# A change to a kernel

A Trainium2 kernel in raw Bass. Each change is traced through the code before it is run; then its result is given, and at the end why.

## The inputs

From the reference program:

~~~python
kernel_name = 'mk_flamingo_gated_d4_seqx_r8_7a48c4'
~~~

The reference program's inputs, by name, type and shape:

~~~text
x: float32 [8, 128, 128]
ctx_1024: float32 [8, 77, 128]
mask_Bx1xS2_ik0: int32 [8, 1, 77]
mask_Bx1xSxS2_ik1: int32 [8, 1, 128, 77]
g_xattn: float32 [4]
g_ffn: float32 [4]
L0_xattn_Wu: float32 [128, 32]
L0_xattn_Wv: float32 [128, 32]
L0_ffn_gate_w: float32 [8, 128]
L0_ffn_wg: float32 [8, 128, 176]
L0_ffn_wu: float32 [8, 128, 176]
L0_ffn_wd: float32 [8, 176, 128]
L0_ffn_swg: float32 [128, 352]
L0_ffn_swu: float32 [128, 352]
L0_ffn_swd: float32 [352, 128]
L1_xattn_Wq: float32 [128, 128]
L1_xattn_bq: float32 [128]
L1_ffn_ln_g: float32 [128]
L1_ffn_ln_b: float32 [128]
L1_ffn_router_w: float32 [128, 8]
L1_ffn_up_W: float32 [8, 128, 512]
L1_ffn_up_b: float32 [8, 512]
L1_ffn_down_W: float32 [8, 512, 128]
L1_ffn_down_b: float32 [8, 128]
L1_ffn_spec0_W: float32 [2, 512, 512]
L1_ffn_spec0_b: float32 [2, 512]
L1_ffn_ln0_g: float32 [2, 512]
L1_ffn_ln0_b: float32 [2, 512]
L1_ffn_spec1a_W: float32 [2, 512, 256]
L1_ffn_spec1a_b: float32 [2, 256]
L1_ffn_spec1b_W: float32 [2, 256, 512]
L1_ffn_spec1b_b: float32 [2, 512]
L1_ffn_ln1_g: float32 [2, 512]
L1_ffn_ln1_b: float32 [2, 512]
L1_ffn_spec2_W: float32 [2, 512, 512]
L1_ffn_spec2_b: float32 [2, 512]
L2_xattn_W: float32 [128, 256]
L2_xattn_b: float32 [128]
L2_ffn_w_gate: float32 [352, 128]
L2_ffn_w_up: float32 [352, 128]
L2_ffn_w_down: float32 [128, 352]
L3_xattn_Wq: float32 [8, 8]
L3_xattn_Wk: float32 [8, 8]
L3_xattn_Wv: float32 [8, 8]
L3_xattn_Wo: float32 [128, 128]
L3_xattn_bo: float32 [128]
L3_ffn_router_w: float32 [128, 8]
L3_ffn_router_b: float32 [8]
L3_ffn_w1: float32 [8, 128, 512]
L3_ffn_b1: float32 [8, 512]
L3_ffn_w2: float32 [8, 512, 128]
L3_ffn_b2: float32 [8, 128]
~~~

## The kernel

This version passes the check below. Parts that the changes do not touch are left out, as marked.

~~~python
import numpy as np
import concourse.bass as bass
from concourse import mybir
from contextlib import ExitStack
B, S, D = 8, 128, 128
T = B * S
KC = 77
NH, DK = 16, 8
R0 = 32
E = 8
HALF = 512
TH = HALF // S
# ... lines 13 to 22 left out
RING = (0, 1, 2, 3, 6, 7)
# ... lines 24 to 30 left out
def plan():
    areas = []
    at = dict(raw=0)
    def area(unit, kind, base, cols, rows=128):
        raw = at["raw"] if at["raw"] + cols <= RAWCOLS else 0
        at["raw"] = raw + cols
        areas.append(dict(unit=unit, kind=kind, base=base, cols=cols, rows=rows, raw=raw, n=len(areas)))
# ... lines 38 to 56 left out
    def piece(kind, layer, e, h, i, **more):
        unit = {0: 0, 1: E0P, 3: E0P + E}[layer] + e
        return dict(kind=kind, layer=layer, e=e, h=h, i=i, unit=unit, **more)
    def strips(unit, kinds=None):
        out = []
        for a in areas:
            if a["unit"] == unit and (kinds is None or a["kind"] in kinds):
                n = -(-a["cols"] // HALF)
                for k in range(n):
                    c0, c1 = a["cols"] * k // n, a["cols"] * (k + 1) // n
                    out.append(dict(kind="split", layer=None, unit=unit, area=a, c0=c0, c1=c1, last=k == n - 1))
# ... lines 68 to 74 stand in the diff
        a = group("gate_up", 0, *x[n], TH) if n < len(x) else []
        b = group("turn0", 0, *x[n - 1], 3, buf=(n - 1) % 4) if 1 <= n <= len(x) else []
# ... lines 77 to 84 stand in the diff
    for e in range(E):
        spec = lambda kind, h, n, **m: group(kind, 1, e, h, n, **m)
# ... lines 87 to 92 left out
            new = strips(E0P + e + 1, ("up", "down"))
# ... lines 94 to 97 left out
        q = []
        if e in (4, 5, 6):
# ... lines 100 to 105 stand in the diff
        elif e % 4 == 1:
            o += weave(spec("spec1a", 0, 2, buf=2, hi="act"), up(e, 1), new[:3])
# ... lines 108 to 112 left out
        elif e % 4 == 2:
            o += weave(spec("spec2", 0, 4, buf=2, hi="act"), up(e, 1), new[:2])
            o += weave(spec("spec2", 1, 4, buf=3, hi="act"), down(e, 0), new[2:], q)
            o += weave(nxt, down(e, 1))
        else:
# ... lines 118 to 134 stand in the diff
            k = s["kind"]
            s["job"] = n["job"]
# ... lines 137 to 149 left out
            elif k in ("up", "spec1a", "spec2", "turn"):
# ... lines 151 to 154 left out
                slot_free.append(n["hid"])
            elif k in ("spec0", "spec1b"):
# ... lines 157 to 166 stand in the diff
        over = [b for b in areas[:a["n"]] if b["raw"] < a["raw"] + a["cols"] and a["raw"] < b["raw"] + b["cols"]]
        a["after_strip"] = max([b["ready"] for b in over], default=0)
    return before, order, readers, slot_free, areas
def program(nc, a, out):
# ... lines 171 to 173 left out
    BEFORE, ORDER, READERS, SLOT_FREE, AREAS = plan()
    NRING = len(RING)
    LAST0, LAST1, LAST3 = ORDER[0][-1], ORDER[1][-1], ORDER[3][-1]
    def group(ring, g):
        return ring[:, (g % 3) * GH * KC:(g % 3 + 1) * GH * KC]
    def area_source(r):
        u, kind = r["unit"], r["kind"]
# ... lines 181 to 188 left out
        layer, e = (1, u - E0P) if u < E0P + E else (3, u - E0P - E)
# ... lines 190 to 196 left out
    def area_loads(r):
        if r["unit"] >= E0P and r["kind"] == "inner" and (r["unit"] - E0P) % 4 == 1:
            g = (r["unit"] - E0P) // 4
            return [(0, 4 * F2, a["L1_ffn_spec1a_W"][g].rearrange("(c p) f -> p c f", p=128)),
                    (4 * F2, 2 * F1, a["L1_ffn_spec1b_W"][g].rearrange("(c p) f -> p c f", p=128))]
# ... lines 202 to 210 stand in the diff
            return ctx.enter_context(nc.sbuf_tensor(name, shape, dt))
        def sem(name):
            return ctx.enter_context(nc.semaphore(name))
        X = sb("X", [128, B, D])
        XN = sb("XN", [128, B, D])
        XT = sb("XT", [128, T])
        XTh = sb("XTh", [128, T], fp32r)
        XTl = sb("XTl", [128, T], fp32r)
        ctx_at = nc.sbuf_base
# ... lines 220 to 222 left out
        RAW = sb("RAW", [128, RAWCOLS])
# ... lines 224 to 232 left out
            return nc.alloc_sbuf_tensor_at(name, shape, fp32, offset=hidden_at + i * hidden_bytes)
        G = sb("G", [128, 4, HALF])
# ... lines 235 to 241 stand in the diff
        ATT = over("ATT", 0, [128, 8 * HALF])
# ... lines 243 to 248 left out
        ON = ATT2[:, 2048:3072]
        TMP = ATT3[:, 0:D]
# ... lines 251 to 262 left out
        ident = sb("ident", [128, 128])
        identb = sb("identb", [128, 128], bf16)
# ... lines 265 to 279 left out
        LG1 = sb("LG1", [128, 4 * 4])
# ... lines 281 to 287 stand in the diff
        W2S = [sb("W2S0", [128, I2]), sb("W2S1", [128, I2])]
# ... lines 289 to 292 left out
        BO3 = sb("BO3", [1, D])
# ... lines 294 to 300 stand in the diff
        ANY = sb("ANY", [128, B])
# ... lines 302 to 307 left out
        MX = sb("MX", [128, NH])
# ... lines 309 to 316 stand in the diff
        in_w2 = sem("in_w2")
        mask1_in, mask3_in = sem("mask1_in"), sem("mask3_in")
        loaded = [sem(f"loaded{r['n']}") for r in AREAS]
        pool_const, pool_step = sem("pool_const"), sem("pool_step")
        dve_step, act_step = sem("dve_step"), sem("act_step")
        const_copied = sem("const_copied")
# ... lines 323 to 329 left out
        v1_ready, k3_full, k3_ready, v3_full, v3_ready = (sem("v1_ready"), sem("k3_full"), sem("k3_ready"),
                                                          sem("v3_full"), sem("v3_ready"))
        bd3_ready = sem("bd3_ready")
        bdk_ready, s_full, sub_done, exp_done = sem("bdk_ready"), sem("s_full"), sem("sub_done"), sem("exp_done")
        pt_full, pt_act, pt_dve, o_full, o_done = sem("pt_full"), sem("pt_act"), sem("pt_dve"), sem("o_full"), sem("o_done")
        ont_full, ont_ready, wo_full = sem("ont_full"), sem("ont_ready"), sem("wo_full")
# ... lines 336 to 344 stand in the diff
        tvar_ready, trstd_ready, norm_done = sem("tvar_ready"), sem("trstd_ready"), sem("norm_done")
        wq_ready, wq_full, wq_copied, xq_ready = sem("wq_ready"), sem("wq_full"), sem("wq_copied"), sem("xq_ready")
        f2_up, f2_silu, f2_q, f2_t, f2_tc, f2_down = (sem("f2_up"), sem("f2_silu"), sem("f2_q"), sem("f2_t"),
                                                      sem("f2_tc"), sem("f2_down"))
        f2_used = sem("f2_used")
        row_ready = sem("row_ready")
        stored = sem("stored")
# ... lines 352 to 362 left out
        def weights(r, c0, c1, rows=None):
            rows = r["rows"] if rows is None else rows
            return WH[0:rows, r["base"] + c0:r["base"] + c1], WL[0:rows, r["base"] + c0:r["base"] + c1]
        SMALL = [
# ... lines 367 to 371 left out
            (RW1[:, :], a["L1_ffn_router_w"]), (UB1[:, :], a["L1_up_b_cols"]),
# ... lines 373 to 382 stand in the diff
            SMALL.append((ROW[p:p + 1, 2 * F1:4 * F1], a["L1_spec1b_b_row"]))
# ... lines 384 to 392 left out
        def _(sp):
# ... lines 394 to 397 left out
            for r in AREAS:
                if r["after_strip"]:
                    sp.wait_ge(lo_done, r["after_strip"])
                for c, n, src in area_loads(r):
                    dst = RAW[0:r["rows"], r["raw"] + c:r["raw"] + c + n]
                    if len(src.shape) == 3:
                        dst = dst.rearrange("p (c n) -> p c n", c=src.shape[1])
                    sp.dma_start(dst, src).then_inc(loaded[r["n"]], 16)
                if r["unit"] == E0P and r["kind"] == "up":
                    for dst, src in LAYER2:
                        sp.dma_start(dst, src).then_inc(in_w2, 16)
                if r["unit"] == E0P + E + 1 and r["kind"] == "down":
# ... lines 410 to 418 stand in the diff
            def step(ins):
                steps[0] += 1
                ins.then_inc(pool_step, 1)
                pool.wait_ge(pool_step, steps[0])
            g = nc.gpsimd
            step(g.memset(ident[:, :], 0.0))
            g.affine_select(out=ident[:, :], in_=ident[:, :], compare_op=ALU.not_equal, fill=1.0, base=0,
                            pattern=[[-1, 128]], channel_multiplier=1).then_inc(pool_const, 1)
# ... lines 427 to 429 left out
            step(g.affine_select(out=HM[:, :], in_=HM[:, :], compare_op=ALU.is_ge, fill=0.0, base=0,
                                 pattern=[[-DK, NH]], channel_multiplier=1))
            g.affine_select(out=HM[:, :], in_=HM[:, :], compare_op=ALU.is_ge, fill=0.0, base=DK - 1,
                            pattern=[[DK, NH]], channel_multiplier=-1).then_inc(pool_const, 1)
# ... lines 434 to 441 left out
            def low_part(s):
# ... lines 443 to 445 left out
                g.tensor_tensor(lo, RAW[0:r["rows"], r["raw"] + s["c0"]:r["raw"] + s["c1"]], hi.bitcast(fp32),
                                ALU.subtract).then_inc(lo_done, 1)
            def mixture(layer):
                for s in ORDER[layer]:
                    if s["kind"] == "split":
                        low_part(s)
                    elif s["kind"] in ("spec0", "spec1b"):
# ... lines 453 to 458 stand in the diff
            def head_keys(layer, kt):
                first = 0 if layer == 1 else B
                for b in range(first, first + B):
# ... lines 462 to 465 left out
                    g.tensor_tensor(BDK[:, b % 2, :].rearrange("p (h k) -> p h k", h=NH),
# ... lines 467 to 472 stand in the diff
            g.tensor_copy(V1[:, :, :].rearrange("k b (h d) -> k b h d", h=NH)[:, :, :, 0:DK],
# ... lines 474 to 492 left out
        def _(act):
# ... lines 494 to 496 left out
            def copy(o, i):
                return s.activation(o, i, ACT.Copy)
            def turned(k, split=False, affine=False):
                for h in range(2):
# ... lines 501 to 503 left out
                    for d in dsts:
                        if affine:
                            last = s.activation(d, PS[6 + h][:, :], ACT.Identity, scale=LNG[:, 0:1], bias=LNG[:, 1:2])
# ... lines 507 to 527 stand in the diff
                    elif kind == "turn0":
                        act.wait_ge(ring_full, j + 1)
                        rows = 128 if i < 2 else 2 * I0 - 256
                        copy(HID[s_["buf"]][0][0:rows, i * HALF:(i + 1) * HALF], bank[0:rows, :]).then_inc(act_high, 1)
                    else:
                        act.wait_ge(ring_full, j + 1)
                        k = s_["g"]
                        if k >= 4:
                            act.wait_ge(split_done, SLOT_FREE[k - 4])
                        scale = 1.0
                        if layer == 3:
                            func, bias = ACT.Relu, FB3[:, 4 * e + i:4 * e + i + 1]
                        elif kind == "up":
                            func, bias = ACT.Gelu, UB1[:, 4 * e + i:4 * e + i + 1]
                        elif kind == "spec1a":
                            func, bias = ACT.Gelu, SB1[:, 2 * (e // 4) + i:2 * (e // 4) + i + 1]
                        elif kind == "spec2":
                            func, bias = ACT.Gelu, SB1[:, 4 + 4 * (e // 4) + i:5 + 4 * (e // 4) + i]
                        else:
                            at = 8 * (e % 4) + 4 * (e // 4) + i
                            func = ACT.Gelu if e % 4 == 0 else ACT.Identity
                            scale, bias = LG1[:, at:at + 1], LB1[:, at:at + 1]
                        last = s.activation(G[:, k % 4, :], bank[:, :], func, bias=bias, scale=scale)
                        if s_["hi"] == "act":
                            last = s.activation(HID[s_["buf"]][0][:, i * HALF:(i + 1) * HALF], bank[:, :], func,
                                                bias=bias, scale=scale)
                        last.then_inc(act_freed, 1)
# ... lines 555 to 576 left out
            for i in range(2):
                act.wait_ge(a0_up, i + 3)
                copy(VP0[:, i * 4 * KC:(i + 1) * 4 * KC], PS[2 + i][0:R0, 0:4 * KC]).then_inc(a0_upc, 1)
            for i in range(2):
                act.wait_ge(a0_sub, i + 1)
                c = slice(i * 4 * KC, (i + 1) * 4 * KC)
                s.activation(PB[:, c], SUB[:, c], ACT.Exp, scale=float(R0) ** -0.5).then_inc(a0_exp, 1)
# ... lines 584 to 595 stand in the diff
            turned(2)
            for i in range(2):
                act.wait_ge(q_full, i + 1)
# ... lines 599 to 606 stand in the diff
            copy(W2Q[:, I2:2 * I2], PS[1][:, 0:I2])
# ... lines 608 to 634 left out
            for i in range(2):
# ... lines 636 to 643 stand in the diff
            steps = [0]
            def step(ins):
                steps[0] += 1
                ins.then_inc(dve_step, 1)
            def settle():
                dve.wait_ge(dve_step, steps[0])
            def now(ins):
                step(ins)
                settle()
            def tg(i):
                return TG[:, i:i + 1]
            def norm(n, src, dst):
# ... lines 656 to 684 left out
            def route(n, layer):
                rt = lambda i: RT[:, i, :]
                rt3 = lambda i: RT[:, i, :].rearrange("p (t e) -> p t e", e=E)
                rev = REV[:, :, :].rearrange("p t e -> p (t e)")
                dve.wait_ge(v1_ready, 1)
                dve.wait_ge(logit_full, n + 1)
                lg = PS[4][:, 0:B * E]
                if layer == 3:
                    now(v.tensor_tensor(rt3(9), lg.rearrange("p (t e) -> p t e", e=E),
                                        RB3[:, :].rearrange("p (o e) -> p o e", o=1).to_broadcast([128, B, E]), ALU.add))
                else:
                    now(v.tensor_copy(rt(9), lg))
                now(v.tensor_reduce(RM[:, 0, :], rt3(9), AX.X, ALU.max))
                v.tensor_tensor(rt3(0), rt3(9), per_token(RM, 0), ALU.subtract).then_inc(dif_ready, 1)
                dve.wait_ge(gate_exp, n + 1)
                if layer == 3:
                    scores, prob = 9, 1
                else:
                    now(v.tensor_reduce(RM[:, 1, :], rt3(1), AX.X, ALU.add))
                    now(v.reciprocal(RM[:, 2, :], RM[:, 1, :]))
                    now(v.tensor_tensor(rt3(2), rt3(1), per_token(RM, 2), ALU.mult))
                    scores = prob = 2
                for pick in range(2):
                    now(v.tensor_reduce(RM[:, 0, :], rt3(scores), AX.X, ALU.max))
                    now(v.tensor_tensor(rt3(3), rt3(scores), per_token(RM, 0), ALU.is_equal))
                    now(v.tensor_tensor(rt(4), rt(3), rev, ALU.mult))
                    now(v.tensor_reduce(RM[:, 0, :], rt3(4), AX.X, ALU.max))
                    now(v.tensor_tensor(rt3(5 + pick), rt3(4), per_token(RM, 0), ALU.is_equal))
                    if pick == 0:
                        now(v.scalar_tensor_tensor(rt(7), rt(5), -1.0e30, rt(scores), ALU.mult, ALU.add))
                        scores = 7
                now(v.tensor_tensor(rt(8), rt(5), rt(6), ALU.add))
                now(v.tensor_tensor(rt(8), rt(8), rt(prob), ALU.mult))
                now(v.tensor_reduce(RM[:, 0, :], rt3(8), AX.X, ALU.add))
                if layer == 0:
# ... lines 720 to 729 stand in the diff
                    dve.wait_ge(ring_full, s["job"] + 1)
                    now(v.bn_stats(ST[:, i, :], bank[:, :]))
                    now(v.bn_aggr(MV[:, i, :], ST[:, i, :]))
                    v.tensor_scalar(VE[:, i:i + 1], MV[:, i, 1:2], EPS, None, ALU.add).then_inc(tvar_ready, 1)
                def tile_scale(s):
                    i = TH * s["h"] + s["i"]
                    bank = PS[RING[s["job"] % NRING]]
                    dve.wait_ge(trstd_ready, s["norm"])
                    v.tensor_scalar(SN[:, s["h"], s["i"] * F1:(s["i"] + 1) * F1], bank[:, :], MV[:, i, 0:1],
                                    RSTD[:, i:i + 1], ALU.subtract, ALU.mult).then_inc(dve_freed, 1)
                for s in ORDER[layer]:
# ... lines 741 to 748 stand in the diff
                        bank = PS[RING[(j + 1) % NRING]]
                        k = s["dve"] - 1
                        dve.wait_ge(act_freed, s["act"])
                        dve.wait_ge(ring_full, j + 2)
# ... lines 753 to 759 stand in the diff
                        last.then_inc(dve_freed, 1)
                    elif kind == "turn0":
                        bank = PS[RING[j % NRING]]
                        rows = 128 if i < 2 else 2 * I0 - 256
                        hi, lo = (m[0:rows, i * HALF:(i + 1) * HALF] for m in HID[s["buf"]])
                        dve.wait_ge(act_high, s["hid"])
                        v.tensor_tensor(lo, bank[0:rows, :], hi.bitcast(fp32), ALU.subtract).then_inc(split_done, 1)
                    elif kind in ("up", "spec1a", "spec2", "turn"):
# ... lines 768 to 772 left out
                        v.tensor_tensor(lo, full, hi.bitcast(fp32), ALU.subtract).then_inc(split_done, 1)
                    elif kind in ("spec0", "spec1b"):
                        tile_stats(s)
                        late = [s]
                        if i == TH - 1:
# ... lines 778 to 799 stand in the diff
                    return PS[g % 3][:, 0:GH * KC].rearrange("p (h k) -> p h k", h=GH)
                def peak(g):
                    dve.wait_ge(s_full, g + 1)
                    v.tensor_reduce(MX[:, (g % 4) * GH:(g % 4 + 1) * GH], bank(g), AX.X, ALU.max).then_inc(max_done, 1)
# ... lines 804 to 905 left out
            for i in range(2):
                dve.wait_ge(a0_o, i + 1)
                for t in range(TH):
                    b = TH * i + t
                    step(v.scalar_tensor_tensor(X[:, b, :], PS[i][:, t * D:(t + 1) * D], RC[:, b:b + 1], X[:, b, :],
                                                ALU.mult, ALU.add))
# ... lines 912 to 923 stand in the diff
            norm(3, X, XN)
            dve.wait_ge(xn_ready, 4 * B)
            norm(4, XN, XM)
# ... lines 927 to 934 stand in the diff
            v.tensor_scalar(CSB.rearrange("p (b s) -> p b s", b=B),
                            CS[:, :].rearrange("p (b o) -> p b o", o=1).to_broadcast([128, B, S]), 1.0 / KC, None,
                            ALU.mult).then_inc(csb_ready, 1)
            for h in range(2):
                dve.wait_ge(a2_full, h + 1)
                xh = X[:, TH * h:TH * h + TH, :].rearrange("p b d -> p (b d)")
# ... lines 941 to 969 left out
            for h in range(2):
                dve.wait_ge(wo_full, h + 1)
                xh = X[:, TH * h:TH * h + TH, :].rearrange("p b d -> p (b d)")
# ... lines 973 to 980 stand in the diff
            def mm(o, l, r, start=True, stop=True):
                return t_.matmul(o, l, r, start=start, stop=stop)
            def mm3(o, l, r, start, stop):
                mm(o, l[0], r[0], start, False)
                mm(o, l[0], r[1], False, False)
                return mm(o, l[1], r[0], False, stop)
            def turn(k, src, ready):
# ... lines 988 to 1001 left out
            def ring(j):
                if j >= NRING:
                    pe.wait_ge(*reader(j - NRING))
                return PS[RING[j % NRING]]
# ... lines 1006 to 1012 stand in the diff
                    def cols(pair, c0, n, p=128):
                        return tuple(m[0:p, c0:c0 + n] for m in pair)
# ... lines 1015 to 1026 left out
                    elif kind == "turn0":
# ... lines 1028 to 1032 left out
                        for t in range(TH):
                            at = t * 2 * I0 + i * 128
                            last = t_.transpose(o[0:rows, t * S:(t + 1) * S], SN[:, h, at:at + rows], ident[:, :])
# ... lines 1036 to 1044 stand in the diff
                        ins = mm3(PS[4 + h][:, :], w, cols(HID[s["buf"]], i * HALF, HALF, rows), first, last)
                        if last:
                            ins.then_inc(y0_full, 1)
                    elif kind == "up":
                        w = weights(use("up"), i * 128, (i + 1) * 128)
                        pe.wait_ge(xtl_ready, first_xtl + 2)
                        mm3(ring(j)[:, :], w, x, True, True).then_inc(ring_full, 1)
# ... lines 1052 to 1061 stand in the diff
                    elif kind in ("spec0", "spec1b"):
                        r = use("inner")
                        if kind == "spec0":
                            src, buf, nf, at, row = "up", h, 4, 0, e // 4
# ... lines 1066 to 1076 stand in the diff
                    elif kind == "turn":
                        if i == 0:
                            pe.wait_ge(dve_freed, max(m["dve"] for m in ORDER[1] if m["kind"] in ("spec0", "spec1b")
                                                      and m["e"] == e and m["h"] == h))
                        o = ring(j)
                        for t in range(TH):
# ... lines 1083 to 1121 stand in the diff
                    b, t = g // NG, g // NG - first
                    if g % NG == 0:
# ... lines 1124 to 1186 left out
                    last.then_inc(a0_o, 1)
            turn(1, *normed(1, XN))
# ... lines 1189 to 1199 stand in the diff
                mm(PS[i][:, :], WQ1[:, :], XT[:, i * HALF:(i + 1) * HALF]).then_inc(q_full, 1)
            pe.wait_ge(v1_ready, 1)
            pe.wait_ge(q_ready, 2)
            attention(0, MB1)
# ... lines 1204 to 1209 stand in the diff
            for t in range(B):
                if t % TH == 0:
# ... lines 1212 to 1281 left out
                    last.then_inc(wo_full, 1)
# ... lines 1283 to 1288 stand in the diff
def layouts(x):
    c = np.ascontiguousarray
# ... lines 1291 to 1299 stand in the diff
    r["L1_bq_col"] = c(x["L1_xattn_bq"].reshape(128, 1))
# ... lines 1301 to 1308 left out
    r["L2_b_row"] = c(x["L2_xattn_b"].reshape(1, -1))
# ... lines 1310 to 1315 stand in the diff
    import concourse.bacc as bacc
# ... lines 1317 to 1326 left out
~~~

## The check

Each version is built for the chip and then run in the instruction-level simulator with its race detector on. The run must end, and the outputs must be finite and agree with the reference within bounds. A version can fail by a data race, a semaphore race, a deadlock, NaN or inf, wrong values, a read of memory that it has not written, or a refusal by the build. The simulator fills memory that was never written with NaN and refuses most reads of bytes that still belong to an earlier tile. The race detector takes semaphore waits and drains, with what follows from them, as order. Queue order serves between TensorE's matmuls and transposes, except in the row-tile case below; on another engine it does not order a compute instruction's write after an earlier compute instruction's read, whatever the distance. It also counts as data races, when nothing orders them, two engines on one PSUM bank and 32-partition quadrant, reads included; two matmuls from different row tiles of one tiling mode into one bank and quadrant; and two Pool instructions in which different Q7 cores both read or both write the same 16 partitions, the cores being counted from each operand's start partition. A wait on an engine's compute instruction covers its earlier compute instructions. Most reads of SBUF or PSUM bytes last written under another tensor's name are refused, padding included.

## Change 1, to the kernel above

~~~diff
--- before.py
+++ after.py
@@ -68,7 +68,7 @@
         return out
     def group(kind, layer, e, h, n, **more):
         return [piece(kind, layer, e, h, i, **more) for i in range(n)]
-    order = {0: [], 1: [], 3: []}
+    order = {0: [dict(kind="route")], 1: [], 3: []}
     before = {0: strips(0) + strips(1), 1: strips(E0P), 3: strips(E0P + E) + strips(E0P + E + 1)}
     x = [(p, h) for p in range(E0P) for h in range(2)]
     for n in range(len(x) + 2):
@@ -77,8 +77,12 @@
         c = group("down0", 0, *x[n - 2], 3, buf=(n - 2) % 4) if n >= 2 else []
         more = strips(n // 2 + 2) if n % 2 == 0 and n // 2 + 2 < E0P else []
         order[0] += weave(a, b, c, more)
+    def down_of(layer, e, h, buf):
+        g = group("down", layer, e, h, 4, buf=buf)
+        first = [piece("wgt", layer, e, k, 0) for k in range(2)] if e == 0 and h == 0 else []
+        return g[:3] + first + [piece("spread", layer, e, h, 0)] + g[3:]
     up = lambda e, h: group("up", 1, e, h, 4, buf=h + (2 if e % 4 == 3 else 0), hi="act")
-    down = lambda e, h: group("down", 1, e, h, TH, buf=h + (0 if e % 4 == 3 and False else 2))
+    down = lambda e, h: down_of(1, e, h, h + 2)
     o = order[1]
     o += up(0, 0)
     wq = [dict(kind="quantise", layer=1, i=i) for i in range(7)]
@@ -100,6 +104,8 @@
             q, wq = wq[:3], wq[3:]
         if e % 4 == 0:
             o += weave(spec("spec0", 0, TH), up(e, 1), new[:4])
+            if e == 0:
+                o.append(dict(kind="route"))
             o += weave(spec("spec0", 1, TH), spec("turn", 0, 4, buf=2, hi="act"), new[4:], q)
             o += weave(spec("turn", 1, 4, buf=3, hi="act"), down(e, 0))
             o += weave(nxt, down(e, 1))
@@ -118,17 +124,17 @@
             o += weave(up(e, 1), new)
             o += weave(nxt, down(e, 0))
             o += down(e, 1)
-    o += group("bias", 1, E, 0, TH, buf=None) + group("bias", 1, E, 1, TH, buf=None)
     x = [(e, h) for e in range(E) for h in range(2)]
     for n in range(len(x) + 2):
         a = group("up", 3, *x[n], 4, buf=n % 4) if n < len(x) else []
         for m in a:
             m["hi"] = "act" if m["i"] % 2 == 0 else "dve"
-        c = group("down", 3, *x[n - 2], TH, buf=(n - 2) % 4) if n >= 2 else []
+        c = down_of(3, *x[n - 2], (n - 2) % 4) if n >= 2 else []
         more = strips(E0P + E + n // 2 + 2) if n % 2 == 0 and n // 2 + 2 < E else []
         order[3] += weave(a, c, more)
-    order[3] += group("bias", 3, E, 0, TH, buf=None) + group("bias", 3, E, 1, TH, buf=None)
-    n = dict(job=0, act=0, dve=0, hid=0, down=0, norm=0, strip=0, g=0)
+        if n == 1:
+            order[3].append(dict(kind="route"))
+    n = dict(job=0, act=0, dve=0, hid=0, down=0, norm=0, strip=0, add=0)
     readers, slot_free = [], []
     for layer in (0, 1, 3):
         for s in before[layer] + order[layer]:
@@ -157,10 +163,14 @@
                 n["dve"] += 1
                 n["norm"] += 1
                 readers.append(("dve", n["dve"]))
-            elif k in ("down", "bias") and s["i"] == TH - 1:
+            elif k in ("wgt", "spread"):
+                n["act"] += 1
+                readers.append(("act", n["act"]))
+            elif k == "down" and s["i"] == 3:
                 n["down"] += 1
+                n["add"] += s["e"] > 0
             n["job"] = len(readers)
-            s.update({c: n[c] for c in ("act", "dve", "hid", "down", "norm")})
+            s.update({c: n[c] for c in ("act", "dve", "hid", "down", "norm", "add")})
     for a in areas:
         over = [b for b in areas[:a["n"]] if b["base"] < a["base"] + a["cols"] and a["base"] < b["base"] + b["cols"]]
         a["after_unit"] = max([b["unit"] for b in over if b["unit"] != a["unit"]], default=None)
@@ -202,9 +212,9 @@
         return [(0, r["cols"], area_source(r))]
     def area_of(unit, kind):
         return next(r for r in AREAS if r["unit"] == unit and r["kind"] == kind)
-    def hidden_ready(unit, h, kinds):
+    def hidden_ready(unit, h, kinds, i):
         return max(s["hid"] for layer in ORDER for s in ORDER[layer]
-                   if s["kind"] in kinds and s["unit"] == unit and s["h"] == h)
+                   if s["kind"] in kinds and s["unit"] == unit and s["h"] == h and s["i"] == i)
     ctx = ExitStack()
     with ctx:
         def sb(name, shape, dt=fp32):
@@ -235,7 +245,9 @@
         turned_at = nc.sbuf_base
         SN = sb("SN", [128, 2, 4 * HALF])
         XM = nc.alloc_sbuf_tensor_at("XM", [128, B, D], fp32, offset=turned_at)
-        WGT = nc.alloc_sbuf_tensor_at("WGT", [E, T], fp32, offset=turned_at + 4 * T)
+        WGS = nc.alloc_sbuf_tensor_at("WGS", [128, B, 3 * 32], bf16, offset=turned_at + 4 * T)
+        WGT = sb("WGT", [3 * 32, T], bf16)
+        PICK = sb("PICK", [3 * 32, E], bf16)
         BDK = nc.alloc_sbuf_tensor_at("BDK", [128, 2, NH * KC], fp32, offset=turned_at)
         HID = [(H1h[:, 0, :], H1l[:, 0, :]), (H1h[:, 1, :], H1l[:, 1, :]),
                (H2h[:, 0, :], H2l[:, 0, :]), (H2h[:, 1, :], H2l[:, 1, :])]
@@ -281,7 +293,7 @@
         LB1 = sb("LB1", [128, 4 * 4])
         ROW = over("ROW", 3, [33, 4 * F1])
         ROWr = sb("ROWr", [33, 4 * F1], fp32r)
-        DB1 = sb("DB1", [E, D])
+        DB1 = sb("DB1", [128, E])
         W2A = sb("W2A", [128, 2 * D])
         B2A = sb("B2A", [1, D])
         W2R = sb("W2R", [128, 3, 3, D])
@@ -294,7 +306,7 @@
         RW3 = sb("RW3", [128, E])
         RB3 = sb("RB3", [128, E])
         FB3 = sb("FB3", [128, 4 * E])
-        DB3 = sb("DB3", [E, D])
+        DB3 = sb("DB3", [128, E])
         MI = nc.alloc_sbuf_tensor_at("MI", [128, B * KC], i32, offset=hidden_at + hidden_bytes + 4 * 2752)
         MB1 = sb("MB1", [128, B * KC], bf16)
         MB3 = nc.alloc_sbuf_tensor_at("MB3", [128, B * KC], bf16, offset=ctx_at + 4 * 10 * B * E)
@@ -309,8 +321,10 @@
         RC = sb("RC", [128, NH])
         RC2 = sb("RC2", [128, NH])
         RT = nc.alloc_sbuf_tensor_at("RT", [128, 10, B * E], fp32, offset=ctx_at)
+        WB = XN[:, :, :].rearrange("p b d -> p (b d)")
+        YW = nc.alloc_sbuf_tensor_at("YW", [128, T], fp32, offset=ctx_at)
         RM = sb("RM", [128, 4, B])
-        WG = sb("WG", [128, 3, B * E])
+        WG = sb("WG", [128, B * E])
         QS = sb("QS", [128, 2, 64])
         PS = [ctx.enter_context(nc.psum_tensor(f"PS{i}", [128, HALF], fp32)) for i in range(8)]
         in_x, in_ctx, in_small = sem("in_x"), sem("in_ctx"), sem("in_small")
@@ -336,9 +350,10 @@
         max_done = sem("max_done")
         csb_ready, a2_full = sem("csb_ready"), sem("a2_full")
         logit_full, dif_ready, gate_exp = sem("logit_full"), sem("dif_ready"), sem("gate_exp")
-        wg_ready, wgt_full, wgt_ready = sem("wg_ready"), sem("wgt_full"), sem("wgt_ready")
+        wg_ready, wgs_ready = sem("wg_ready"), sem("wgs_ready")
         hi_done, lo_done = sem("hi_done"), sem("lo_done")
-        y0_full, y0_copied, y0_turned = sem("y0_full"), sem("y0_copied"), sem("y0_turned")
+        y0_full, y0_copied, y_turned = sem("y0_full"), sem("y0_copied"), sem("y_turned")
+        y_added, x_done = sem("y_added"), sem("x_done")
         act_high = sem("act_high")
         ring_full, act_freed, dve_freed = sem("ring_full"), sem("act_freed"), sem("dve_freed")
         split_done, down_full, down_free = sem("split_done"), sem("down_full"), sem("down_free")
@@ -373,10 +388,10 @@
             (SB1[:, 0:4], a["L1_spec1a_b_cols"]), (SB1[:, 4:12], a["L1_spec2_b_cols"]),
             (LG1[:, 0:8], a["L1_ln0_g_cols"]), (LG1[:, 8:16], a["L1_ln1_g_cols"]),
             (LB1[:, 0:8], a["L1_ln0_b_cols"]), (LB1[:, 8:16], a["L1_ln1_b_cols"]),
-            (DB1[:, :], a["L1_ffn_down_b"]), (B2A[:, :], a["L2_b_row"]),
+            (DB1[:, :], a["L1_down_b_T"]), (B2A[:, :], a["L2_b_row"]),
             (WQK[:, :], a["L3_WqkvT_heads"]), (WO3[:, :], a["L3_Wo_T"]), (BO3[:, :], a["L3_bo_row"]),
             (RW3[:, :], a["L3_ffn_router_w"]), (RB3[:, :], a["L3_ffn_router_b"].partition_broadcast(128)),
-            (FB3[:, :], a["L3_b1_cols"]), (DB3[:, :], a["L3_ffn_b2"]),
+            (FB3[:, :], a["L3_b1_cols"]), (DB3[:, :], a["L3_b2_T"]),
         ]
         for p in (0, 32):
             SMALL.append((ROW[p:p + 1, 0:2 * F1], a["L1_spec0_b_row"]))
@@ -410,9 +425,11 @@
                     sp.wait_ge(down_full, LAST1["down"])
                     sp.dma_start(MI[:, :].rearrange("q (b k) -> q b k", b=B),
                                  a["mask_Bx1xSxS2_ik1"].rearrange("b o q k -> q (b o) k")).then_inc(mask3_in, 16)
-            sp.wait_ge(down_free, LAST3["down"])
-            sp.dma_start(out.rearrange("b p d -> p b d"), X[:, :, :]).then_inc(stored, 16)
-            sp.wait_ge(stored, 16)
+            for h in range(2):
+                sp.wait_ge(x_done, h + 1)
+                sp.dma_start(out[TH * h:TH * h + TH].rearrange("b p d -> p b d"),
+                             X[:, TH * h:TH * h + TH, :]).then_inc(stored, 16)
+            sp.wait_ge(stored, 32)
         @block.gpsimd
         def _(pool):
             steps = [0]
@@ -453,6 +470,13 @@
                         i = TH * s["h"] + s["i"]
                         pool.wait_ge(tvar_ready, s["norm"])
                         g.tensor_tensor(RSTD[:, i:i + 1], VE[:, i:i + 1], MHALF[:, 0:1], ALU.pow).then_inc(trstd_ready, 1)
+                    elif s["kind"] == "down" and s["i"] == 3 and s["e"] > 0:
+                        d = s["down"]
+                        pool.wait_ge(down_free, d)
+                        y = XT[:, s["h"] * HALF:(s["h"] + 1) * HALF]
+                        if s["add"] > 1:
+                            pool.wait_ge(y_added, s["add"] - 1)
+                        g.tensor_tensor(y, y, YW[:, (d % 2) * HALF:(d % 2 + 1) * HALF], ALU.add).then_inc(y_added, 1)
             def prepare(layer):
                 for s in BEFORE[layer]:
                     low_part(s)
@@ -467,6 +491,10 @@
                                     keys.to_broadcast([128, NH, KC]), heads.to_broadcast([128, NH, KC]),
                                     ALU.mult).then_inc(bdk_ready, 1)
             rstd(0)
+            step(g.memset(PICK[:, :], 0.0))
+            for k in range(3):
+                step(g.affine_select(out=PICK[:, :], in_=PICK[:, :], compare_op=ALU.not_equal, fill=1.0,
+                                     base=-32 * k, pattern=[[-1, E]], channel_multiplier=1))
             prepare(0)
             pool.wait_ge(in_ctx, 16)
             step(g.memset(V1[:, :, :], 1.0))
@@ -507,21 +535,28 @@
                         else:
                             last = copy(d, PS[6 + h][:, :])
                     last.then_inc(xt_ready, 1)
-            def mixture(layer):
+            def mixture(n, layer):
                 for s_ in ORDER[layer]:
                     kind = s_["kind"]
                     if kind in ("split", "quantise", "down", "down0", "spec0", "spec1b"):
                         continue
+                    if kind == "route":
+                        gate(n)
+                        continue
                     e, h, i, j = s_["e"], s_["h"], s_["i"], s_["job"]
                     bank = PS[RING[j % NRING]]
-                    if kind == "bias":
-                        if i == 0:
-                            n = (0 if layer == 1 else 2) + h
-                            act.wait_ge(wgt_full, n + 1)
-                            copy(WGT[:, h * HALF:(h + 1) * HALF], PS[6 + h][0:E, :]).then_inc(wgt_ready, 1)
+                    if kind == "wgt":
+                        act.wait_ge(ring_full, j + 1)
+                        copy(WGT[:, h * HALF:(h + 1) * HALF], bank[0:96, :]).then_inc(act_freed, 1)
+                    elif kind == "spread":
+                        act.wait_ge(ring_full, j + 1)
+                        d = s_["down"] + 1
+                        if d > 2:
+                            act.wait_ge(down_free, d - 2)
+                        copy(WB[:, (d % 2) * HALF:(d % 2 + 1) * HALF], bank[:, :]).then_inc(act_freed, 1)
                     elif kind == "gate_up":
                         act.wait_ge(ring_full, j + 1)
-                        k = s_["dve"] - s_["hid"] * 0 - 1
+                        k = s_["dve"] - 1
                         if k >= 4:
                             act.wait_ge(dve_freed, k - 3)
                         s.activation(G[:, k % 4, 0:2 * I0], bank[:, 0:2 * I0], ACT.Silu).then_inc(act_freed, 1)
@@ -584,12 +619,11 @@
             for i in range(2):
                 act.wait_ge(a0_pt, i + 1)
                 copy(PT[:, i * HALF:(i + 1) * HALF], PS[6 + i][0:KC, :]).then_inc(a0_ptc, 1)
-            def gate(n, d):
+            def gate(n):
                 act.wait_ge(dif_ready, n + 1)
-                s.activation(RT[:, 1, :], d, ACT.Exp).then_inc(gate_exp, 1)
+                s.activation(RT[:, 1, :], RT[:, 0, :], ACT.Exp).then_inc(gate_exp, 1)
             turned(1, split=True)
-            gate(0, RT[:, 0, :])
-            mixture(0)
+            mixture(0, 0)
             for i in range(2):
                 act.wait_ge(y0_full, i + 1)
                 copy(XT[:, i * HALF:(i + 1) * HALF], PS[4 + i][:, :]).then_inc(y0_copied, 1)
@@ -599,8 +633,7 @@
                 s.activation(QT[:, i * HALF:(i + 1) * HALF], PS[i][:, :], ACT.Identity, bias=BQ1[:, 0:1]).then_inc(q_ready, 1)
             attention(0, float(DK) ** -0.5)
             turned(3, split=True, affine=True)
-            gate(1, RT[:, 0, :])
-            mixture(1)
+            mixture(1, 1)
             turned(4)
             act.wait_ge(wq_full, 1)
             copy(W2Q[:, 0:I2], PS[0][:, 0:I2])
@@ -636,8 +669,7 @@
                 act.wait_ge(ont_full, i + 1)
                 copy(ONT[:, i * HALF:(i + 1) * HALF], PS[i][:, :]).then_inc(ont_ready, 1)
             turned(7, split=True)
-            gate(2, RT[:, 0, :])
-            mixture(3)
+            mixture(2, 3)
         @block.vector
         def _(dve):
             v = nc.vector
@@ -720,10 +752,33 @@
                     now(v.tensor_scalar(RM[:, 0, :], RM[:, 0, :], 1e-20, None, ALU.add))
                 now(v.reciprocal(RM[:, 1, :], RM[:, 0, :]))
                 now(v.tensor_tensor(rt3(8), rt3(8), per_token(RM, 1), ALU.mult))
-                v.tensor_scalar(WG[:, n, :], rt(8), tg(4 + layer), None, ALU.mult).then_inc(wg_ready, 1)
+                v.tensor_scalar(WG[:, :], rt(8), tg(4 + layer), None, ALU.mult).then_inc(wg_ready, 1)
+                dve.wait_ge(wg_ready, n + 1)
+                if layer > 0:
+                    part = lambda k: WGS[:, :, 32 * k:32 * k + E]
+                    wg = WG[:, :].rearrange("p (t e) -> p t e", e=E)
+                    now(v.memset(WGS[:, :, :], 0.0))
+                    now(v.tensor_copy(part(0), wg))
+                    now(v.tensor_tensor(rt3(8), wg, part(0), ALU.subtract))
+                    now(v.tensor_copy(part(1), rt3(8)))
+                    v.tensor_tensor(part(2), rt3(8), part(1), ALU.subtract).then_inc(wgs_ready, 1)
             def mixture(n, layer):
-                dve.wait_ge(wg_ready, n + 1)
                 late = []
+                owed = []
+                def weigh(s):
+                    d, h, e = s["down"], s["h"], s["e"]
+                    dve.wait_ge(down_full, d)
+                    dve.wait_ge(act_freed, s["act"])
+                    at = slice((d % 2) * HALF, (d % 2 + 1) * HALF)
+                    if e == 0:
+                        dst = XT[:, h * HALF:(h + 1) * HALF]
+                    else:
+                        dst = YW[:, at]
+                        if s["add"] > 2:
+                            dve.wait_ge(y_added, s["add"] - 2)
+                    db = DB1 if layer == 1 else DB3
+                    v.scalar_tensor_tensor(dst, PS[4 + d % 2][:, :], db[:, e:e + 1], WB[:, at],
+                                           ALU.add, ALU.mult).then_inc(down_free, 1)
                 def tile_stats(s):
                     i = TH * s["h"] + s["i"]
                     bank = PS[RING[s["job"] % NRING]]
@@ -741,8 +796,12 @@
                     kind, i, j = s["kind"], s.get("i"), s["job"]
                     h, e = s.get("h"), s.get("e")
                     ready, late = late, []
+                    if owed and s["job"] >= owed[0]["job"] + WEIGH_JOBS:
+                        weigh(owed.pop(0))
                     if kind == "split":
                         high_part(s)
+                    elif kind == "route":
+                        route(n, layer)
                     elif kind == "quantise":
                         quantise_weights(i)
                     elif kind == "gate_up":
@@ -753,7 +812,7 @@
                         t = TH * h + i
                         for m in range(2):
                             x = 2 * e + m
-                            w = WG[:, n, t * E + x:t * E + x + 1] if x < E else tg(4)
+                            w = WG[:, t * E + x:t * E + x + 1] if x < E else tg(4)
                             c = slice(m * I0, (m + 1) * I0)
                             last = v.scalar_tensor_tensor(SN[:, h, i * 2 * I0 + m * I0:i * 2 * I0 + (m + 1) * I0],
                                                           bank[:, c], w, G[:, k % 4, c], ALU.mult, ALU.mult)
@@ -778,22 +837,20 @@
                             for m in ready:
                                 tile_scale(m)
                             ready, late = [s], []
-                    elif kind in ("down", "bias") and i == TH - 1:
-                        d = s["down"]
-                        dve.wait_ge(down_full, d)
-                        for t in range(TH):
-                            b = TH * h + t
-                            x = X[:, b, :]
-                            y = PS[4 + d % 2][:, t * D:(t + 1) * D]
-                            if kind == "bias":
-                                last = v.tensor_tensor(x, y, x, ALU.add)
-                            else:
-                                w = WG[:, n, b * E + e:b * E + e + 1]
-                                last = v.scalar_tensor_tensor(x, y, w, x, ALU.mult, ALU.add)
-                        last.then_inc(down_free, 1)
-                        dve.wait_ge(down_free, d)
+                    elif kind == "down" and i == 3:
+                        owed.append(s)
                     for m in ready:
                         tile_scale(m)
+                for s in owed:
+                    weigh(s)
+            def summed(n, last=False):
+                for h in range(2):
+                    dve.wait_ge(y_turned, 2 * n + h + 1)
+                    xh = X[:, TH * h:TH * h + TH, :].rearrange("p b d -> p (b d)")
+                    v.tensor_tensor(xh, PS[6 + h][:, :], xh, ALU.add).then_inc(x_done if last else dve_step, 1)
+                    if not last:
+                        steps[0] += 1
+                settle()
             def attention(first, layer):
                 g0 = first * NG
                 def bank(g):
@@ -912,12 +969,8 @@
             settle()
             norm(1, X, XN)
             low_of_xt(1, 0)
-            route(0, 0)
             mixture(0, 0)
-            for h in range(2):
-                dve.wait_ge(y0_turned, h + 1)
-                xh = X[:, TH * h:TH * h + TH, :].rearrange("p b d -> p (b d)")
-                now(v.tensor_tensor(xh, PS[6 + h][:, :], xh, ALU.add))
+            summed(0)
             norm(2, X, XN)
             prepare(1)
             attention(0, 1)
@@ -927,8 +980,8 @@
             now(v.scalar_tensor_tensor(X[:, :, :].rearrange("p b d -> p (b d)"), XN[:, :, :].rearrange("p b d -> p (b d)"),
                                        tg(5), X[:, :, :].rearrange("p b d -> p (b d)"), ALU.mult, ALU.add))
             low_of_xt(3, 1)
-            route(1, 1)
             mixture(1, 1)
+            summed(1)
             norm(5, X, XN)
             prepare(3)
             now(v.tensor_reduce(CS[:, :], CT[:, :].rearrange("p (b k) -> p b k", b=B), AX.X, ALU.add))
@@ -973,8 +1026,8 @@
                 now(v.scalar_tensor_tensor(xh, PS[2 + h][:, :], tg(3), xh, ALU.mult, ALU.add))
             norm(8, X, XN)
             low_of_xt(7, 2)
-            route(2, 3)
             mixture(2, 3)
+            summed(2, last=True)
         @block.tensor
         def _(pe):
             t_ = nc.tensor
@@ -1006,7 +1059,7 @@
             def mixture(n, layer, first_xtl):
                 for s in ORDER[layer]:
                     kind = s["kind"]
-                    if kind in ("split", "quantise"):
+                    if kind in ("split", "quantise", "route"):
                         continue
                     e, h, i, j, u = s["e"], s["h"], s["i"], s["job"], s["unit"]
                     x = (XTh[:, h * HALF:(h + 1) * HALF], XTl[:, h * HALF:(h + 1) * HALF])
@@ -1036,9 +1089,9 @@
                         last.then_inc(ring_full, 1)
                     elif kind == "down0":
                         if i == 0:
-                            pe.wait_ge(split_done, hidden_ready(u, h, ("turn0",)))
                             use("down")
                             use("down_rest")
+                        pe.wait_ge(split_done, hidden_ready(u, h, ("turn0",), i))
                         rows = 128 if i < 2 else 2 * I0 - 256
                         w = weights(area_of(u, "down"), i * D, (i + 1) * D) if i < 2 else weights(area_of(u, "down_rest"), 0, D)
                         first, last = e == 0 and i == 0, e == E0P - 1 and i == 2
@@ -1052,10 +1105,10 @@
                     elif kind in ("spec1a", "spec2"):
                         width = F2 if kind == "spec1a" else F1
                         r = use("inner")
-                        if i == 0:
-                            pe.wait_ge(split_done, hidden_ready(u, h, ("up",)))
                         o = ring(j)
                         for f in range(4):
+                            if i == 0:
+                                pe.wait_ge(split_done, hidden_ready(u, h, ("up",), f))
                             at = f * width + i * 128
                             last = mm3(o[:, :], weights(r, at, at + 128), cols(HID[h], f * HALF, HALF), f == 0, f == 3)
                         last.then_inc(ring_full, 1)
@@ -1066,11 +1119,12 @@
                         else:
                             src, buf, nf, at, row = "spec1a", 2 + h, 2, 4 * F2, 2 + e // 4
                         if i == 0:
-                            pe.wait_ge(split_done, hidden_ready(u, h, (src,)))
                             pe.wait_ge(row_ready, 1)
                         o = ring(j)
                         mm(o[:, :], onesr[:, :], ROWr[:, row * F1:(row + 1) * F1], True, False)
                         for f in range(nf):
+                            if i == 0:
+                                pe.wait_ge(split_done, hidden_ready(u, h, (src,), f))
                             last = mm3(o[:, :], cols(HID[buf], f * HALF + i * S, S),
                                        weights(r, at + f * F1, at + (f + 1) * F1), False, f == nf - 1)
                         last.then_inc(ring_full, 1)
@@ -1083,39 +1137,40 @@
                             at = t * F1 + i * 128
                             last = t_.transpose(o[:, t * S:(t + 1) * S], SN[:, h, at:at + 128], ident[:, :])
                         last.then_inc(ring_full, 1)
+                    elif kind == "wgt":
+                        if h == 0:
+                            pe.wait_ge(wgs_ready, n)
+                        o = ring(j)
+                        for t in range(TH):
+                            last = mm(o[0:96, t * S:(t + 1) * S], WGS[:, TH * h + t, :], identb[:, :])
+                        last.then_inc(ring_full, 1)
+                    elif kind == "spread":
+                        if e == 0 and h == 0:
+                            pe.wait_ge(act_freed, s["act"] - 1)
+                            pe.wait_ge(pool_step, 6)
+                        mm(ring(j)[:, :], PICK[:, e:e + 1].to_broadcast([96, 128]),
+                           WGT[:, h * HALF:(h + 1) * HALF]).then_inc(ring_full, 1)
                     elif kind == "down":
                         r = use("down")
-                        d = s["down"] if i == TH - 1 else s["down"] + 1
+                        d = s["down"] if i == 3 else s["down"] + 1
+                        kinds = ("up",) if layer == 3 or e % 4 == 3 else ("spec2", "turn")
+                        pe.wait_ge(split_done, hidden_ready(u, h, kinds, i))
                         if i == 0:
-                            kinds = ("up",) if layer == 3 or e % 4 == 3 else ("spec2", "turn")
-                            pe.wait_ge(split_done, hidden_ready(u, h, kinds))
                             if d > 2:
                                 pe.wait_ge(down_free, d - 2)
-                            if e == 0:
+                            if e == 0 and h == 1:
                                 pe.wait_ge(wg_ready, n + 1)
-                        for f in range(4):
-                            last = mm3(PS[4 + d % 2][:, i * D:(i + 1) * D], cols(HID[s["buf"]], f * HALF + i * S, S),
-                                       weights(r, f * D, (f + 1) * D), f == 0, f == 3)
-                        if i == TH - 1:
+                        last = mm3(PS[4 + d % 2][:, :], weights(r, i * D, (i + 1) * D), cols(HID[s["buf"]], i * HALF, HALF),
+                                   i == 0, i == 3)
+                        if i == 3:
                             last.then_inc(down_full, 1)
-                    elif kind == "bias":
-                        db = DB1 if layer == 1 else DB3
-                        d = s["down"] if i == TH - 1 else s["down"] + 1
-                        if h == 0 and i == 0:
-                            pe.wait_ge(act_freed, s["act"])
-                            pe.wait_ge(dve_freed, s["dve"])
-                            for k in range(2):
-                                for t in range(TH):
-                                    b = TH * k + t
-                                    last = mm(PS[6 + k][0:E, t * S:(t + 1) * S], WG[:, n, b * E:(b + 1) * E], ident[:, :])
-                                last.then_inc(wgt_full, 1)
-                        if i == 0:
-                            pe.wait_ge(wgt_ready, (0 if layer == 1 else 2) + h + 1)
-                            pe.wait_ge(down_free, d - 2)
-                        b = TH * h + i
-                        last = mm(PS[4 + d % 2][:, i * D:(i + 1) * D], WGT[:, b * S:(b + 1) * S], db[:, :])
-                        if i == TH - 1:
-                            last.then_inc(down_full, 1)
+            def turn_back(n):
+                for b in range(B):
+                    if n == 0:
+                        pe.wait_ge(y0_copied, b // TH + 1)
+                    last = t_.transpose(PS[6 + b // TH][:, (b % TH) * D:(b % TH + 1) * D], XT[:, b * S:(b + 1) * S], ident[:, :])
+                    if b % TH == TH - 1:
+                        last.then_inc(y_turned, 1)
             def attention(first, mb):
                 g0 = first * NG
                 def scores(g):
@@ -1189,11 +1244,7 @@
             logits(0, GW0[:, :], 1)
             mixture(0, 0, 0)
             pe.wait_ge(split_done, LAST0["hid"])
-            for b in range(B):
-                pe.wait_ge(y0_copied, b // TH + 1)
-                last = t_.transpose(PS[6 + b // TH][:, (b % TH) * D:(b % TH + 1) * D], XT[:, b * S:(b + 1) * S], ident[:, :])
-                if b % TH == TH - 1:
-                    last.then_inc(y0_turned, 1)
+            turn_back(0)
             turn(2, *normed(2, XN))
             for i in range(2):
                 pe.wait_ge(xt_ready, 4 + i + 1)
@@ -1204,6 +1255,9 @@
             turn(3, *normed(4, XM))
             logits(1, RW1[:, :], 3)
             mixture(1, 1, 2)
+            pe.wait_ge(y_added, LAST1["add"])
+            pe.wait_ge(act_freed, LAST1["act"])
+            turn_back(1)
             turn(4, *normed(5, XN))
             pe.wait_ge(csb_ready, 1)
             pe.wait_ge(in_w2, 16 * len(LAYER2))
@@ -1283,6 +1337,10 @@
             turn(7, *normed(8, XN))
             logits(2, RW3[:, :], 7)
             mixture(2, 3, 4)
+            pe.wait_ge(y_added, LAST3["add"])
+            pe.wait_ge(act_freed, LAST3["act"])
+            turn_back(2)
+WEIGH_JOBS = 1
 GH = 4
 NG = NH // GH
 TURN_LAG, EVAC_LAG, VALUE_LAG, WEIGH_LAG = 3, 3, 5, 7
@@ -1291,9 +1349,9 @@
     cols = lambda m: c(np.moveaxis(m.reshape(m.shape[0], -1, 128), 2, 0).reshape(128, -1))
     own = ["x", "ctx_1024", "mask_Bx1xS2_ik0", "mask_Bx1xSxS2_ik1", "g_xattn", "g_ffn", "L0_xattn_Wu", "L0_xattn_Wv",
            "L0_ffn_wg", "L0_ffn_wu", "L0_ffn_wd", "L0_ffn_swg", "L0_ffn_swu", "L0_ffn_swd",
-           "L1_ffn_router_w", "L1_ffn_up_W", "L1_ffn_down_W", "L1_ffn_down_b", "L1_ffn_spec0_W", "L1_ffn_spec1a_W",
+           "L1_ffn_router_w", "L1_ffn_up_W", "L1_ffn_down_W", "L1_ffn_spec0_W", "L1_ffn_spec1a_W",
            "L1_ffn_spec1b_W", "L1_ffn_spec2_W", "L2_ffn_w_gate", "L2_ffn_w_up", "L2_ffn_w_down",
-           "L3_ffn_router_w", "L3_ffn_router_b", "L3_ffn_w1", "L3_ffn_w2", "L3_ffn_b2"]
+           "L3_ffn_router_w", "L3_ffn_router_b", "L3_ffn_w1", "L3_ffn_w2"]
     r = {n: c(x[n]) for n in own}
     r["L0_gate_T"] = c(x["L0_ffn_gate_w"].T)
     r["L1_Wq_T"] = c(x["L1_xattn_Wq"].T)
@@ -1310,6 +1368,8 @@
     r["L3_WqkvT_heads"] = c(np.tile(np.concatenate([x[f"L3_xattn_W{k}"].T for k in "qkv"], axis=1), (NH, 1)))
     r["L3_Wo_T"] = c(x["L3_xattn_Wo"].T)
     r["L3_bo_row"] = c(x["L3_xattn_bo"].reshape(1, -1))
+    r["L1_down_b_T"] = c(x["L1_ffn_down_b"].T)
+    r["L3_b2_T"] = c(x["L3_ffn_b2"].T)
     r["L3_b1_cols"] = cols(x["L3_ffn_b1"])
     return r
 def kernel(**inputs):
~~~

### Trace

1. Diff inventory.
- `plan`: a `route` entry heads layer 0, stands after the first `spec0`/`up` weave of expert 0 in layer 1, and after n == 1 in layer 3. `down` becomes 4 pieces plus `spread` (and two `wgt` at e == 0, h == 0). `bias` goes. Counter `add` is new.
- `hidden_ready` takes an `i`.
- SBUF: `WGS` bf16 [128, 8, 96] at `turned_at + 4 * T`; `WGT`, `PICK` are own tensors; `DB1`, `DB3` are transposed; `WB` is a view of `XN`; `YW` is at `ctx_at`, as `RT` is; `WG` shrinks to one layer.
- Semaphores: `wgs_ready`, `y_turned`, `y_added`, `x_done`; `wgt_full`, `wgt_ready`, `y0_turned` go.
- SP: two stores of X halves. Pool: accumulate into `XT`, build `PICK`. ACT: `wgt`, `spread`, `gate`. DVE: `route` in the mixture, `weigh`, `summed`. PE: `wgt`, `spread`, transposed `down`, `turn_back`.

2. Shapes of the new matmuls. `wgt` takes `WGS[:, TH * h + t, :]` as [128, 96] against `identb` [128, 128], giving [96, 128] in `o[0:96, ...]`. `spread` takes a broadcast [96, 128] stationary and `WGT` [96, 512], giving [128, 512], one 2 KiB bank. Both operands are bf16 in SBUF. Rows 0+e, 32+e, 64+e are picked by the three diagonals `base=-32 * k`, and the gaps are zero from the memset. Shapes and values agree.

3. PSUM banks 4 and 5. Does `down` overwrite the logits in `PS[4]` before `route` reads them? In layer 1 the first group has d = 1, bank `PS[5]`; the second has d = 2, bank `PS[4]`, and `if e == 0 and h == 1: pe.wait_ge(wg_ready, n + 1)` stands first. Sixteen groups per layer make layer 3 start at d = 17, again `PS[5]`, then `PS[4]`. That wait closes the place.

4. `weigh`, `YW` and Pool. For e = 0 the destination is `XT`; for e = 1, h = 0 in layer 1, d = 3 and add = 1, so `YW` slot 1 is written. Pool waits `down_free >= 3` and adds. At add = 3 DVE waits `y_added >= 1`, which freed slot 1. At add = 2 Pool waits `y_added >= 1`. Slot reuse is ordered. `WB` slot d % 2 is rewritten after `down_free >= d - 2`, the matching reader.

5. `YW` over `RT`. `RT` reads end with the instruction that increments `wgs_ready`; `wgt` on PE waits for it, ACT waits for PE, and `weigh` waits `act_freed`. The first `YW` write therefore follows the last `RT` read.

6. `WGS` over `SN`. `SN` is [128, 2, 2048] fp32 at `turned_at`, so half h = 0 holds bytes 0 to 8191. `WGS` starts at 4 * 1024 = 4096 and holds 8 * 96 * 2 = 1536 bytes, so it covers bytes 4096 to 5631, which is `SN[:, 0, 1024:1408]`. Is `SN[:, 0, :]` live when `route` writes `WGS`?

7. Layer 1, e = 0, in order: `weave(spec("spec0", 0, TH), up(e, 1), new[:4])`, then `route`, then `weave(spec("spec0", 1, TH), spec("turn", 0, 4, ...), ...)`. `tile_scale` writes `SN[:, h, i * F1:(i + 1) * F1]` from a whole 512-column bank, so F1 = 512. Tile i = 0 writes 0:512, i = 2 writes 1024:1536, i = 3 writes 1536:2048. At i = 3 the `if i == TH - 1` branch flushes the late list, so all four are written before `route`.

8. `route(1, 1)` has layer > 0 and runs `now(v.memset(WGS[:, :, :], 0.0))` and the three part writes. `turn` for h = 0 comes later in the list and reads `SN[:, h, at:at + 128]` with `at = t * F1 + i * 128`. At t = 2: i = 0 reads 1024:1152, i = 1 reads 1152:1280, i = 2 reads 1280:1408, and i = 3 reads 1408:1536. The first three pieces read bytes that the memset overwrites; the fourth lies outside.

9. Could some wait order those reads against the memset? At i = 0 PE waits `dve_freed` up to the largest `dve` of `spec0` with this e and h, so only the scales of h = 0, which stand before `route`. The preceding `spec0` h = 1 piece waits for `split_done` of `up` h = 1, also before `route`.

10. Ring waits: `reader(j - NRING)` reaches six jobs back. The second weave holds eight ring jobs, J to J + 7, so its first six wait only for readers of jobs before `route`. If the weave alternates (its body is left out), turns 0, 1, 2 are at about J to J + 5. In any placement, a turn among the first six jobs has no wait reaching `route`, and four `spec0` pieces cannot push every turn past them. Turn 0 is thus unordered with the `WGS` writes.

11. The other direction: does DVE wait for the turns before the memset? `route` waits `v1_ready`, `logit_full`, and `gate_exp`; `logits(1, RW1[:, :], 3)` is issued on PE before the mixture. None of them comes from a turn. DVE writing and PE reading the same SBUF bytes have no order either way, and the Trainium skill's architecture page says that engines run in parallel and are ordered only by semaphores.

12. What the simulation meets. If a turn reads first, the memset races with that read. If the memset comes first, the turn also reads `SN` bytes last written as `WGS`, a refused or wrong read. After step 9 frees PE, at most two `spec0` pieces of 13 matmuls each precede turn 0, while `route` has some thirty settled DVE instructions before its memset, so the read-first order is the likelier one. The race itself exists on both.

13. Remaining places. Layer 3 has no `SN` use in its mixture, so `WGS` is free there. `turn_back(1)` waits `y_added` and `act_freed`, and Pool's last add covers XT; `summed` waits `y_turned`, increments `x_done` twice, and each store waits for its half. `MB3` overlaps `YW`, but its conversion lines are left out. The `pool_step` count of 6 depends partly on lines left out.

14. Weighing: the alias of `WGS` and `SN[:, 0, 1024:1408]` with no wait between the `route` writes and the first turns is a fault whatever the timing. For turn 0, wrong values would only follow on one of the two orders. The forecast is a data race in SBUF.

Verdict before the run: it fails with a data race (chance of passing: 4 in 100).

### Result

The version failed with a data race.

~~~text
RaceCondition: Single-core race (core 0)
WRITE(WGS_50) without proper synchronization with prior op READ(SN) which is PE instruction #969, but this WRITE is only synchronized with PE instructions through #940.
Prior Instruction I-6032 :  PE Matmult out=[dt.float32@PS6_set+256:[[512, 128], [1, 128]]] in=[dt.float32@ident_set:[[128, 128], [1, 128]], dt.float32@SN_set+1024:[[4096, 128], [1, 128]]] start_tensor_calc=True stop_tensor_calc=True is_transpose=True tile_size=(128, 128) tile_position=(0, 0) 
Current Instruction I-2894 : DVE Memset wait:S[wg_ready]>=2 out=[dt.uint32@WGS_50_set:[[384, 128], [1, 384]]] mode=Const constant=0  update:S[dve_step]++1
~~~

## Trying a fix

Step 8 found it: the DVE memset of `WGS_50` overwrites `SN` while PE transpose #969 reads at `SN_set+1024`; DVE is synchronized with PE only through #940. `WGS` needs idle bytes; `XN` is idle until `spread` fills `WB`, after `wgt` has read `WGS`.

~~~diff
--- before.py
+++ after.py
@@ -223,4 +223,5 @@
             return ctx.enter_context(nc.semaphore(name))
         X = sb("X", [128, B, D])
+        xn_at = nc.sbuf_base
         XN = sb("XN", [128, B, D])
         XT = sb("XT", [128, T])
@@ -246,5 +247,5 @@
         SN = sb("SN", [128, 2, 4 * HALF])
         XM = nc.alloc_sbuf_tensor_at("XM", [128, B, D], fp32, offset=turned_at)
-        WGS = nc.alloc_sbuf_tensor_at("WGS", [128, B, 3 * 32], bf16, offset=turned_at + 4 * T)
+        WGS = nc.alloc_sbuf_tensor_at("WGS", [128, B, 3 * 32], bf16, offset=xn_at)
         WGT = sb("WGT", [3 * 32, T], bf16)
         PICK = sb("PICK", [3 * 32, E], bf16)
~~~

`route` writes `WGS` after `logit_full`, past the uses of the normalized input. PE reads it in `wgt` before `spread`, whose `ring_full` admits the ACT writes to `WB`. No SBUF is added, and 1536 bytes fit in the 4096 of `XN`. The risks are a left-out reader of `XN`, or a second race in the new `PICK`, `YW` or `XT` paths that the first one hid; a pass is still likelier than not. Chance of passing: 76 in 100.

The patched version passed the check.

The run confirms that `WGS` at `xn_at` passes the check; the patched version was not run on a chip. The patch cures the fault: `WGS` leaves `SN`, and no wait is added. The early `route`, its overlap with the turns and the SBUF total stay. That no left-out line reads `XN` in that interval rests on the passing run.

## Why change 1 failed

Deciding rule: the check counts waits and what follows from them as order, and the Trainium skill's architecture page says that engines are synchronized only through semaphores. No wait, direct or through others, puts the `WGS` writes after the turn reads.

Before the change `WGT` began at this same offset, on 8 partitions, but ACT filled it at `bias` after a wait for `wgt_full`. A PE matmul behind all the turns increments that semaphore, so the turns were over.

A chip could be harmed: if the DVE writes came first, the turn would transpose gate bits.

The trace in hindsight. Steps 6 to 11 decided it: the overlap, the turn reads at 1024, and the missing wait in front of the memset agree with the message, which reports only the direction from the read to the write. Step 12 expected the read to come first, as the run showed.

Step 12's "some thirty settled DVE instructions before its memset" is too high. For layer 1, `route` has 21 `now` instructions before the memset; the subtraction and the `WG` product, ordered through other semaphores, make 23. The conclusion stands.

Step 10 assumed an alternating weave, whose body is left out, but argued for any placement as well. Step 13 left the `MB3` conversion and the `pool_step` count of 6 open; the patched version leaves both as they were and passes the check.

To carry over. When a change puts a new buffer inside another's bytes and moves its writer into the middle of a phase, compute the overlapping range and look for a wait, or a chain of waits, that puts the new write after the old buffer's last reads of that range.
